# A change to a kernel

A Trainium2 kernel in raw Bass. Each change is traced through the code before it is run; then its result is given, and at the end why.

## The inputs

From the reference program:

~~~python
kernel_name = 'mk_adj_resnorm_d4_adj_r2_ce3f48'
~~~

The reference program's inputs, by name, type and shape:

~~~text
x: float32 [5120, 64]
adj: float32 [5120, 5120]
L0_gnn_W_u: float32 [64, 64]
L0_gnn_diag_u: float32 [2048]
L0_gnn_par_u: float32 [2]
L0_gnn_W_i: float32 [64, 64]
L0_gnn_diag_i: float32 [3072]
L0_gnn_par_i: float32 [2]
L0_gnn_ln_gamma: float32 [64]
L0_gnn_ln_beta: float32 [64]
L2_gnn_W: float32 [128, 64]
L2_gnn_b: float32 [64]
L3_gnn_weight: float32 [4, 64, 64]
L3_gnn_bias: float32 [64]
~~~

## The kernel

This version passes the check below. Parts that the changes do not touch are left out, as marked.

~~~python
from contextlib import ExitStack
import concourse.bass as bass
from concourse import mybir
F32 = mybir.dt.float32
ALU = mybir.AluOpType
ACT = mybir.ActivationFunctionType
AX = mybir.AxisListType
P = 128
LN_EPS = 1e-5
L2_EPS = 1e-12
def build(nc, x, adj, w_u, diag_u, par_u, w_i, diag_i, par_i, gamma, beta, l2_w, l2_b, l3_w, l3_b, out):
    N, F = x.shape
    BLK = 512
    NB = N // BLK
    TB = BLK // P
    NT = N // P
    UB = diag_u.shape[0] // BLK
    UT = UB * TB
    SWEEPS = 6
    HEAD = (0,) + (SWEEPS - 1) * (2,)
    SLOW_ENDS = (1, 2)
    QUICK_ENDS = (3, 4)
    LATE_HEAD = 2
    REACH = 12
    HOLD, HELD = (3, 5), 3
    HT = TB // 2
    RING, NAT, NAT_FAR = 12, 6, 2
    SLOTS, BASE_SLOT = 16, 16
    BLOCKS = NB * NB
    COLUMN = NB // 2
    LATE = 8
    assert NB % 2 == 0 and RING >= NB + 2 and RING + NAT - NAT_FAR == SLOTS
    at_dram = nc.dram_tensor("a_transposed", [NB, NB, P, TB * BLK], F32, kind="Internal").ap()
    a_blocks = adj.rearrange("(t p) j -> p t j", p=P)
    x_rows = x.rearrange("(t p) f -> p t f", p=P)
    out_rows = out.rearrange("(t p) f -> p t f", p=P)
    ctx = ExitStack()
    with ctx:
        def sb(name, shape, dt=F32):
            return ctx.enter_context(nc.sbuf_tensor(name, shape, dt))
        def pb(name):
            return ctx.enter_context(nc.psum_tensor(name, [P, BLK], F32))
        def sem(name):
            return ctx.enter_context(nc.semaphore(name))
        blk = sb("blk", [P, SLOTS, TB, BLK])
        rows = sb("rows", [P, NT, F])
        part = sb("part", [P, N])
        row_part = sb("row_part", [P, NT, NB])
        inv_deg = sb("inv_deg", [P, NT])
        u_rows = sb("u_rows", [P, TB, F])
        u_turned = sb("u_turned", [P, BLK])
        x_turned = u_turned[0:F, :]
        ta, tb_, tc, centred = (sb(f"temp{k}", [P, TB, F]) for k in range(4))
        stats = sb("stats", [P, TB, nc.vector.BN_STATS_DIM])
        mean_var = sb("mean_var", [P, TB, nc.vector.BN_AGGR_DIM])
        row_sum = sb("row_sum", [P, TB])
        power_in = sb("power_in", [P, TB])
        power_out = sb("power_out", [P, TB])
        ident = sb("ident", [P, P])
        ident2 = sb("ident2", [P, F])
        w0 = sb("w0", [P, 2, F])
        first_copy = sb("first_copy", [P, 1])
        w2x = sb("w2x", [P, 2, F])
        w3x = sb("w3x", [P, 3, F])
        x_close = sb("x_close", [P, TB, F])
        u_last = x_close
        twice = sb("twice", [P, 2, F])
        wide = sb("wide", [P, 2, 2, F])
        diag_flat = sb("diag_flat", [NT, P])
        diag = sb("diag", [P, NT])
        par = sb("par", [P, 2, 2])
        par_prod = sb("par_prod", [P, 2])
        vec = sb("vec", [P, 4, F])
        minus_half = sb("minus_half", [P, TB])
        with nc.sbuf_tensor("nat_far", [P, NAT_FAR, TB, BLK], F32) as nat_far, \
                nc.sbuf_tensor("e", [P, NT, F], F32) as e_rows:
            pass
        vectors = sb("vectors", [P, NT, 2, F])
        with nc.sbuf_tensor("early_blk", [P, TB, BLK], F32) as early_blk:
            pass
        base = sb("base", [P, NT, F])
# ... lines 82 to 111 left out
        e_ready = sem("e_ready")
        nat_loaded = [sem(f"nat_loaded{k}") for k in range(NAT)]
        quarter_loaded = [sem(f"quarter_loaded{c}") for c in range(TB - 1)]
        nat_summed = sem("nat_summed")
        u_added = sem("u_added")
        u_copied = sem("u_copied")
        u_back = sem("u_back")
        u_ready = sem("u_ready")
        turned = sem("turned")
        at_evacuated = sem("at_evacuated")
        at_stored = [sem(f"at_stored{k}") for k in range(RING)]
        multiplied = sem("multiplied")
        h_added = sem("h_added")
        last_h_done = sem("last_h_done")
        hy_ready = sem("hy_ready")
        raw_loaded = [sem(f"raw_loaded{k}") for k in range(SLOTS + 1)]
        block_done = sem("block_done")
        own_copied = sem("own_copied")
        kept = sem("kept")
        own_added = sem("own_added")
        last_added = sem("last_added")
        y_added = sem("y_added")
        y_back = sem("y_back")
        y_used = sem("y_used")
        var_ready = sem("var_ready")
        pow_ready = sem("pow_ready")
        rows_ready = sem("rows_ready")
        out_ready = sem("out_ready")
        stored = sem("stored")
        block = ctx.enter_context(nc.Block())
        N_CONSTS, N_WEIGHTS = 4, 22
        N_ROOTS = 6 * NB
        BASES = (1, 2)
        def at(s, r):
            return NB - 1 - r if s % 2 == 0 else r
        BOTH, END, BEGIN, LAST = range(4)
        SPLIT = 4
        blocks = []
        after, mid, ahead = {}, {}, {}
        def then(what, s, r, where=None):
            after.setdefault(len(blocks), []).append((what, s, r))
            if where is not None:
                where.setdefault(len(blocks), []).append((what, s, r))
        for s in range(SWEEPS):
            head = HEAD[s]
            if s == SWEEPS - 1:
                for r in range(head + 1, NB):
                    blocks += [(s, r, q, END) for q in range(r)]
                    then("turn", s, r, mid)
                break
            if s == 0:
                for r in range(NB - 1):
                    blocks += [(s, r, q, BEGIN) for q in range(r + 1)]
                    then("keep", s, r)
                blocks += [(s, NB - 1, q, BEGIN) for q in range(NB - 1)]
            else:
                def diagonal(rows):
                    for r in rows:
                        blocks.append((s, r, r, BEGIN))
                        then("keep", s, r)
                for c in range(head):
                    diagonal([c])
                    blocks += [(s, r, c, BEGIN) for r in range(c + 1, head + 1)]
                    if c == 0 and s == LATE_HEAD:
                        then("turn", s, head, ahead)
                late = [head]
                for r in range(head + 1, NB - 1 if s in SLOW_ENDS else NB):
                    blocks += [(s, r, q, BOTH) for q in range(r - 1)]
                    if r % 2 == 1 and head + 2 < r < NB - 1:
                        diagonal(late)
                        late = []
                    blocks += [(s, r, r - 1, BOTH)]
                    then("turn", s, r, mid)
                    late.append(r)
                if s in SLOW_ENDS:
# ... lines 187 to 190 left out
                    blocks += [(s, r, q, LAST) for q in range(whole, r)]
                    then("turn", s, r, mid)
                    blocks += [(s, r, q, BEGIN) for q in range(whole, r)]
                    diagonal([r - 1])
# ... lines 195 to 200 left out
            then("keep", s, NB - 1)
            then("turn", s + 1, 0, mid)
            blocks += [(s + 1, r, 0, END) for r in range(1, after_head + 1)]
            blocks += second if s in (0, 1) else []
            for r in range(1, after_head + (0 if s + 1 == LATE_HEAD else 1)):
                then("turn", s + 1, r, ahead if s + 1 < SWEEPS - 1 else mid)
        both_at = {(s, r): b for b, events in after.items() for what, s, r in events if what == "both"}
        turn_at = {(s, r): b for b, events in after.items() for what, s, r in events if what == "turn"}
        for s in BASES:
            for r in range(NB):
                if r < 4:
                    b = turn_at[s, 4] + 1 + 2 * r
                elif r < NB - 2:
                    b = turn_at[s, r + 1] + 3
                elif r == NB - 2:
                    b = turn_at[s, NB - 1]
                else:
# ... lines 218 to 221 left out
                events = after.setdefault(b + 1, [])
                if ("turn", s + 1, 0) in events:
                    events.insert(events.index(("turn", s + 1, 0)), ("base", s, r))
                else:
                    events.append(("base", s, r))
        group = [(("both", "both", "own", "last")[which], s, r) for s, r, q, which in blocks]
        def opens(b):
            return group[b] not in group[:b]
        def closes(b):
            return group[b] not in group[b + 1:]
        in_both = [(s, r) for s in range(1, SWEEPS - 1) for r in range(HEAD[s] + 1, NB)]
        def n_kept(s, r):
            return sum(k <= (s, r) for k in in_both)
        def nat_slot(n):
            return RING + n % NAT if n % NAT < NAT - NAT_FAR else None
        def nat(n):
            return nat_far[:, n % NAT - (NAT - NAT_FAR)] if nat_slot(n) is None else blk[:, nat_slot(n)]
        left_turned = {n % RING: n for n in range(BLOCKS - RING, BLOCKS)}
        left_nat = {nat_slot(n): n for n in range(BLOCKS - NAT, BLOCKS) if nat_slot(n) is not None}
        spans, span_of = [[(i, NB - 1), []] for i in range(NB)], []
        for b, (s, r, q, which) in enumerate(blocks):
            key = at(s, r), at(s, q)
            found = [n for n in range(len(spans)) if spans[n][0] == key
                     and (n < NB and not spans[n][1]
                          or spans[n][1] and (b - spans[n][1][-1] <= REACH or s in HOLD and q < r <= HELD))]
            if found:
                spans[found[-1]][1].append(b)
# ... lines 249 to 254 left out
        last_use[BASE_SLOT] = -BLOCKS
        first_base = min(b for b, events in after.items() for what, s, r in events if what == "base")
        for slot in range(SLOTS):
            if slot in left_nat:
                last_use[slot] = left_nat[slot] - 2 * BLOCKS
            elif left_turned[slot] < BLOCKS - NB:
                last_use[slot] = left_turned[slot] - BLOCKS
            else:
# ... lines 263 to 265 left out
        for key, its in spans[NB:]:
            slot = min(range(SLOTS + (its[-1] < first_base)), key=lambda n: last_use[n])
            assert last_use[slot] < its[0]
            slot_of.append(slot)
# ... lines 270 to 272 left out
        def raw(slot):
            return early_blk[:, :, :] if slot == BASE_SLOT else blk[:, slot]
        def half(k):
            return slice(k % 2 * F, (k % 2 + 1) * F)
        def y_parts(s, r):
            return slice(0, P) if s == SWEEPS - 1 or r <= HEAD[s] else half(s - 1)
        @block.sync
        def _(sp):
            for n in range(BLOCKS):
                j, i = divmod(n, NB)
                if n >= NAT:
                    sp.wait_ge(turned, TB * (n - NAT + 1))
                    sp.wait_ge(u_added, n - NAT + 1)
                    sp.wait_ge(nat_summed, n - NAT + 1)
                if n == 0:
                    for c in range(TB - 1):
                        sp.dma_start(nat(0)[:, c, :], a_blocks[:, c, 0:BLK]).then_inc(quarter_loaded[c], 16)
                    sp.dma_start(nat(0)[:, TB - 1, :], a_blocks[:, TB - 1, 0:BLK]).then_inc(nat_loaded[0], 16)
                else:
                    sp.dma_start(nat(n), a_blocks[:, i * TB:(i + 1) * TB, j * BLK:(j + 1) * BLK])\
                        .then_inc(nat_loaded[n % NAT], 16)
                if n < NB:
                    tiles = slice(n * TB, (n + 1) * TB)
                    sp.dma_start(rows[:, tiles, :], x_rows[:, tiles, :]).then_inc(x_loaded[n], 16)
            n_there = [0] * RING
            def wait_stored(n):
                if n_there[n % RING] < n // RING + 1:
                    n_there[n % RING] = n // RING + 1
                    sp.wait_ge(at_stored[n % RING], 16 * n_there[n % RING])
            for (i, j), slot, b in loads:
                wait_stored(NB * j + i)
                if slot < RING:
                    wait_stored(left_turned[slot])
                if b >= 0:
                    sp.wait_ge(block_done, b + 1)
                elif slot == BASE_SLOT:
                    sp.wait_ge(u_added, BLOCKS)
                elif slot < RING:
                    sp.wait_ge(multiplied, left_turned[slot] + 1)
                else:
                    sp.wait_ge(turned, TB * (left_nat[slot] + 1))
                    sp.wait_ge(u_added, left_nat[slot] + 1)
                    sp.wait_ge(nat_summed, left_nat[slot] + 1)
                sp.dma_start(raw(slot).rearrange("p t n -> p (t n)"), at_dram[i, j])\
                    .then_inc(raw_loaded[slot], 16)
            for r in range(NB):
                sp.wait_ge(out_ready, r + 1)
                i = at(SWEEPS - 1, r)
                sp.dma_start(out_rows[:, i * TB:(i + 1) * TB, :], rows[:, i * TB:(i + 1) * TB, :])\
                    .then_inc(stored, 16)
            sp.wait_ge(stored, 16 * NB)
        @block.gpsimd
        def _(pool):
            nc.gpsimd.memset(ident[:, :], 0.0).then_inc(ident_ready, 1)
            pool.wait_ge(ident_ready, 1)
            nc.gpsimd.affine_select(out=ident[:, :], in_=ident[:, :], compare_op=ALU.not_equal, fill=1.0,
                                    base=0, pattern=[[-1, P]], channel_multiplier=1).then_inc(ident_ready, 1)
            with pool.Fori(0, N_ROOTS) as n:
                pool.wait_ge(var_ready, n + 1)
                nc.gpsimd.tensor_tensor(power_out[:, :], power_in[:, :], minus_half[:, :], ALU.pow)\
                    .then_inc(pow_ready, 1)
        @block.scalar
        def _(act):
            def const(dst, src, loaded=consts_loaded):
                act.dma_start(dst, src).then_inc(loaded, 16)
            const(diag_flat[0:UT, :], diag_u.rearrange("(t p) -> t p", p=P))
            const(diag_flat[UT:NT, :], diag_i.rearrange("(t p) -> t p", p=P))
            for h in range(2):
                const(w0[half(h), 0, :], w_u)
            const(par[:, 0, :], par_u.partition_broadcast(P), par_loaded)
            const(par[:, 1, :], par_i.partition_broadcast(P), par_loaded)
            act.wait_ge(ident_ready, 2)
            nc.scalar.activation(first_copy[:, :], ident[:, 0:1], ACT.Copy)
            def load_rows_of_l0():
                for k, v in enumerate((gamma, beta, l2_b, l3_b)):
                    const(vec[:, k, :], v.partition_broadcast(P), weights_loaded)
            def load_x_weights():
                for h in range(2):
                    const(w2x[half(h), 0, :], l2_w[0:F, :], weights_loaded)
                    const(w2x[half(h), 1, :], l2_w[F:2 * F, :], weights_loaded)
                    const(w3x[half(h), 0, :], l3_w[0], weights_loaded)
                    const(w3x[half(h), 1, :], l3_w[3], weights_loaded)
                    const(w3x[half(h), 2, :], l3_w[2], weights_loaded)
            def load_turn_weights():
                for h in range(2):
                    const(twice[half(h), 0, :], l2_w[F:2 * F, :], weights_loaded)
                    const(twice[half(h), 1, :], l3_w[3], weights_loaded)
                    for k in range(2):
                        const(wide[half(h), k, 1, :], l3_w[k + 1], weights_loaded)
            def store(n):
                j, i = divmod(n, NB)
                act.wait_ge(at_evacuated, TB * (n + 1))
                act.dma_start(at_dram[i, j], blk[:, n % RING].rearrange("p t n -> p (t n)"))\
                    .then_inc(at_stored[n % RING], 16)
            def n_stored(n):
                return max(0, n + 1 - max(0, LATE - n // NB))
            for n in range(BLOCKS):
                if n >= RING:
                    act.wait_ge(multiplied, n - RING + 1)
                    act.wait_ge(at_stored[n % RING], 16 * (n // RING))
                for t in range(TB):
                    act.wait_ge(turned, TB * n + t + 1)
                    nc.scalar.activation(blk[:, n % RING, t, :], ps_t[t][:, :], ACT.Copy)\
                        .then_inc(at_evacuated, 1)
                    if t == 0 and n % 2 == 1:
                        for k in range(n_stored(n - 2), n_stored(n)):
                            if k < n:
                                store(k)
                if n % 2 == 1 and n_stored(n) == n + 1:
                    store(n)
                if n == 0:
                    for h in range(2):
                        const(w0[half(h), 1, :], w_i, w_i_loaded)
                if n == NB + 1:
                    load_rows_of_l0()
                if n == NB + 5:
                    load_x_weights()
                if n == NB + 9:
                    load_turn_weights()
            def keep_own(b, s, r):
                act.wait_ge(block_done, b)
                act.wait_ge(y_back, NB * s + r + 1)
                i = at(s, r)
                parts = half(s - 1) if (s, r) in in_both else slice(0, P)
                nc.scalar.activation(part[parts, i * BLK:(i + 1) * BLK], ps_own[s == 0][r % 2][parts, :],
                                     ACT.Copy).then_inc(own_copied, 1)
            for b in sorted(after):
                for what, s, r in after[b]:
                    if what == "keep":
                        keep_own(b, s, r)
                    if what == "copy_x":
                        m = NB * (s - BASES[0]) + r
                        act.wait_ge(rows_ready, NB * s + r + 1)
                        nc.scalar.activation(x_close[:, :, :],
                                             vectors[:, at(s, r) * TB:(at(s, r) + 1) * TB, s % 2, :],
                                             ACT.Copy).then_inc(x_closed, 1)
                        if m > 0:
                            act.wait_ge(xw_ready, NB * s + r)
                        act.wait_ge(xt_ready, NB * s + r + 1)
                        nc.scalar.activation(u_turned[:, 0:HT * P], ps_xt[:, 0:HT * P], ACT.Copy)\
                            .then_inc(xt_copied, 1)
        @block.tensor
        def _(pe):
            pe.wait_ge(ident_ready, 2)
            def turn_diag():
                pe.wait_ge(consts_loaded, 16 * N_CONSTS)
                pe.matmul(diag_in, diag_flat[:, :], ident[0:NT, 0:NT], start=True, stop=True)\
                    .then_inc(diag_turned, 1)
            def turn_x_in(i):
                pe.wait_ge(x_loaded[i], 16)
                if i > 1:
                    pe.wait_ge(xw_used, i - 1)
                for u in range(HT):
                    mm = pe.transpose(ps_h[i % 2][:, u * P:(u + 1) * P],
                                      rows[:, i * TB + 2 * u:i * TB + 2 * u + 2, :].rearrange("p t f -> p (t f)"),
                                      ident[:, :])
                mm.then_inc(xt_ready, 1)
            def times_w(i):
                pe.wait_ge(xt_copied, i + 1)
                if i > 0:
                    pe.wait_ge(xw_used, i)
                pe.wait_ge(w_i_loaded if i >= UB else consts_loaded, 32 if i >= UB else 16 * N_CONSTS)
                for t in range(TB):
                    xw_t = (xw_even if t % 2 == 0 else xw_odd[i % 2])[:, t // 2, :]
                    mm = pe.matmul(xw_t, x_in_turned[i % 2][half(t), t // 2 * P:(t // 2 + 1) * P],
                                   w0[half(t), int(i >= UB), :], start=True, stop=True)
                mm.then_inc(xw_ready, 1)
            def turn_block(n):
                pe.wait_ge(nat_loaded[n % NAT], 16 * (n // NAT + 1))
                for t in range(TB):
                    if n > 0:
                        pe.wait_ge(at_evacuated, TB * (n - 1) + t + 1)
                    for c in range(TB):
                        mm = pe.transpose(ps_t[t][:, c * P:(c + 1) * P], nat(n)[:, c, t * P:(t + 1) * P],
                                          ident[:, :])
                    mm.then_inc(turned, 1)
            def turn_first():
                for c in range(TB):
                    if c < TB - 1:
                        pe.wait_ge(quarter_loaded[c], 16)
                    else:
                        pe.wait_ge(nat_loaded[0], 16)
                    for t in range(TB):
                        mm = pe.transpose(ps_t[t][:, c * P:(c + 1) * P], nat(0)[:, c, t * P:(t + 1) * P], ident[:, :])
                        if c == TB - 1:
                            mm.then_inc(turned, 1)
            def u_part(n):
                j, i = divmod(n, NB)
                pe.wait_ge(nat_loaded[n % NAT], 16 * (n // NAT + 1))
                if j == 0:
                    pe.wait_ge(e_ready, i + 1)
                elif j > 1 and i == 0:
                    pe.wait_ge(u_ready, j - 1)
                for c in range(TB):
                    mm = pe.matmul(ps_u[j % 2][half(c), :], e_rows[:, i * TB + c, :], nat(n)[:, c, :],
                                   start=i == 0 and c < 2, stop=i == NB - 1 and c >= TB - 2)
                mm.then_inc(u_added, 1)
            def u_turn_back(j):
                pe.wait_ge(u_copied, j + 1)
                for t in range(TB):
                    mm = pe.transpose(ps_u[j % 2][:, t * P:(t + 1) * P], u_turned[:, t * P:(t + 1) * P], ident[:, :])
                mm.then_inc(u_back, 1)
            def h_part(n):
                pe.wait_ge(u_ready, n // NB + 1)
                pe.wait_ge(at_evacuated, TB * (n + 1))
                if n > 1:
                    pe.wait_ge(h_added, n - 1)
                for t in range(TB):
                    mm = pe.matmul(ps_h[n % 2][half(t), :], u_rows[:, t, :], blk[:, n % RING, t, :],
                                   start=t < 2, stop=t >= TB - 2)
                mm.then_inc(multiplied, 1)
            for k in range(16):
                pe.transpose(ps_h[1][:, k % TB * P:(k % TB + 1) * P], ident[:, :], ident[:, :])
# ... lines 486 to 510 left out
            TURN = (None, as_it_is, twice[:, 0, :], wide[:, 0].rearrange("p k f -> p (k f)"),
                    wide[:, 1].rearrange("p k f -> p (k f)"), None)
            def turn(s, r):
                i, n = at(s, r), NB * s + r
                if r > 0:
# ... lines 516 to 523 left out
                if s in (1, SWEEPS - 1):
                    for t in range(TB):
                        mm = pe.transpose(ps_t[n % 2][:, t * P:(t + 1) * P],
                                          part[:, i * BLK + t * P:i * BLK + (t + 1) * P], ident[:, :])
                    mm.then_inc(y_back, 1)
                    return
                dst = yw_wide[n % 2] if s in (3, 4) else yw[n % 2][0]
                for t in range(TB):
                    mm = pe.matmul(dst[:, t, :], part[:, i * BLK + t * P:i * BLK + (t + 1) * P],
                                   TURN[s], start=True, stop=True)
                mm.then_inc(y_back, 1)
            def turn_x(s, r):
                m = NB * (s - BASES[0]) + r
                pe.wait_ge(x_closed, m + 1)
                if m > 0:
                    pe.wait_ge(xt_copied, NB * s + r)
                    pe.wait_ge(xw_used, NB * s + r)
                else:
                    pe.wait_ge(own_copied, NB)
                for u in range(HT):
                    mm = pe.transpose(ps_xt[:, u * P:(u + 1) * P],
                                      x_close[:, 2 * u:2 * u + 2, :].rearrange("p t f -> p (t f)"), ident[:, :])
                mm.then_inc(xt_ready, 1)
            def times_x(s, r):
                pe.wait_ge(xt_copied, NB * s + r + 1)
                weights = (w2x if s == 1 else w3x)[:, 0:2, :].rearrange("p k f -> p (k f)")
                for t in range(TB):
                    mm = pe.matmul(xw[t % 2][:, t // 2, :],
                                   u_turned[half(t), t // 2 * P:(t // 2 + 1) * P],
                                   weights[half(t)], start=True, stop=True)
                mm.then_inc(xw_ready, 1)
            DO = {"turn": turn, "turn_x": turn_x, "times_x": times_x}
            def multiply_block(b):
# ... lines 557 to 589 left out
                for t in range(TB):
# ... lines 591 to 602 left out
                    mm = pe.matmul(acc, left, tiles[:, t, :], start=first, stop=last)
                mm.then_inc(block_done, 1)
            def last_h_part(e):
                if e < 2:
                    pe.wait_ge(h_added, BLOCKS - NB + e - 1)
                elif e >= len(ps_last_h):
                    pe.wait_ge(hy_ready, e - len(ps_last_h) + 1)
                for t in range(TB):
                    mm = pe.matmul(ps_last_h[e % len(ps_last_h)][half(t), :], u_last[:, t, :],
                                   blk[:, (BLOCKS - 1 - e) % RING, t, :],
                                   start=t < 2, stop=t >= TB - 2)
                mm.then_inc(last_h_done, 1)
            row_0 = [[b for b in range(len(blocks)) if blocks[b][0] == 0 and blocks[b][1] == r]
                     for r in range(NB - 2)]
            pe.wait_ge(at_evacuated, TB * BLOCKS)
            last_h_part(0)
            for e in range(NB):
# ... lines 620 to 623 left out
                for t in range(TB):
                    mm = pe.transpose(ps_t[e % 2][:, t * P:(t + 1) * P],
                                      part[:, i * BLK + t * P:i * BLK + (t + 1) * P], ident[:, :])
                mm.then_inc(y_back, 1)
                for k in range(1 if e == 0 else e + 4, min(e + 5, NB)):
                    last_h_part(k)
# ... lines 630 to 636 left out
        def _(dve):
            V = nc.vector
# ... lines 639 to 641 left out
            def by_pairs(t):
                return t[:, :, :].rearrange("p (t k) f -> p k t f", k=2)
            def copy_x_in(i):
                dve.wait_ge(xt_ready, i + 1)
                if i > 1:
                    dve.wait_ge(xw_ready, i - 1)
                V.tensor_copy(x_in_turned[i % 2], ps_h[i % 2][:, 0:HT * P]).then_inc(xt_copied, 1)
            def make_e(i):
                tiles = slice(i * TB, (i + 1) * TB)
                dve.wait_ge(xw_ready, i + 1)
                diag_i = diag[:, tiles].rearrange("p (t k) -> p k t", k=2)
                for k in range(2):
                    V.tensor_tensor(by_pairs(ta)[:, k], (xw_even, xw_odd[i % 2])[k],
                                    diag_i[:, k].unsqueeze(2).broadcast_to([P, HT, F]), ALU.mult)
                dve.drain().then_inc(xw_used, 1)
                V.tensor_tensor(e_rows[:, tiles, :], rows[:, tiles, :], ta[:, :, :], ALU.add).then_inc(e_ready, 1)
                dve.drain()
            def add_h(n):
                cols = slice(n % NB * BLK, (n % NB + 1) * BLK)
                dve.wait_ge(multiplied, n + 1)
                if n < NB:
                    V.tensor_copy(part[:, cols], ps_h[n % 2][:, :]).then_inc(h_added, 1)
                else:
                    V.tensor_tensor(part[:, cols], part[:, cols], ps_h[n % 2][:, :], ALU.add)\
                        .then_inc(h_added, 1)
            def copy_u(j):
                dve.wait_ge(u_added, NB * (j + 1))
                V.tensor_copy(u_turned[:, :], ps_u[j % 2][:, :]).then_inc(u_copied, 1)
            def copy_u_rows(j):
                dve.wait_ge(u_back, j + 1)
                V.reduce_sum((u_rows if j < NB - 1 else u_last)[:, :, :], back_halves[j % 2], AX.X).then_inc(u_ready, 1)
            def sum_rows(n):
                j, i = divmod(n, NB)
                dve.wait_ge(nat_loaded[n % NAT], 16 * (n // NAT + 1))
                V.reduce_sum(row_part[:, i * TB:(i + 1) * TB, j], nat(n), AX.X).then_inc(nat_summed, 1)
            def double_x(i):
                dve.wait_ge(weights_loaded, 16 * N_WEIGHTS)
                x_i = rows[:, i * TB:(i + 1) * TB, :]
                V.scalar_tensor_tensor(out=x_i, in0=x_i, scalar=2.0,
                                       in1=vec[:, 1, :].unsqueeze(1).broadcast_to([P, TB, F]),
                                       op0=ALU.mult, op1=ALU.add)
# ... lines 683 to 714 left out
            roots = [0]
            def ask_root():
                dve.drain().then_inc(var_ready, 1)
                roots[0] += 1
                return roots[0]
            def over_rows(v):
                return v.unsqueeze(2).broadcast_to([P, TB, F])
            def vec_rows(k):
                return vec[:, k, :].unsqueeze(1).broadcast_to([P, TB, F])
            def rows_of(t, i):
                return t[:, i * TB:(i + 1) * TB]
            def vectors_of(k, i):
                return rows_of(vectors, i)[:, :, k % 2, :]
            def moments(src):
                for t in range(TB):
                    V.bn_stats(stats[:, t, :], src[:, t, :])
                dve.drain()
                for t in range(TB):
                    V.bn_aggr(mean_var[:, t, :], stats[:, t, :])
                dve.drain()
            def norm(src, dst, meanwhile=None):
                moments(src)
                V.tensor_scalar(power_in[:, :], mean_var[:, :, 1], LN_EPS, None, ALU.add)
                asked = ask_root()
                V.tensor_tensor(centred[:, :, :], src[:, :, :], over_rows(mean_var[:, :, 0]), ALU.subtract)
                dve.drain()
                if meanwhile is not None:
                    meanwhile()
                dve.wait_ge(pow_ready, asked)
                V.tensor_tensor(dst, centred[:, :, :], over_rows(power_out[:, :]), ALU.mult)
            def times_plus(dst, left, by_row, right):
                for t in range(TB):
                    V.scalar_tensor_tensor(out=dst[:, t, :], in0=left[:, t, :], scalar=by_row[:, t:t + 1],
                                           in1=right[:, t, :], op0=ALU.mult, op1=ALU.add)
            def end_l0(i, n, meanwhile=None, soon=None):
                x_i = rows_of(rows, i)
                dve.wait_ge(y_back, n + 1)
# ... lines 752 to 759 left out
                dve.drain()
                dve.wait_ge(pow_ready, asked)
                times_plus(ta, tb_, power_out, x_i)
                dve.drain()
                norm(ta, vectors_of(0, i), meanwhile)
                dve.drain().then_inc(rows_ready, 1)
            def end_l1(i, n, meanwhile=None, soon=None):
                x_i = vectors_of(0, i)
                V.tensor_scalar(tb_[:, :, :], x_i, 0.9, 1.0, ALU.mult, ALU.add)
                dve.wait_ge(y_back, n + 1)
                V.reduce_sum(tc[:, :, :], y_halves[n % 2], AX.X)
                dve.drain().then_inc(y_used, 1)
                V.scalar_tensor_tensor(out=ta[:, :, :], in0=tc[:, :, :], scalar=0.01, in1=x_i,
                                       op0=ALU.mult, op1=ALU.mult)
                dve.drain()
                V.reduce_sum(row_sum[:, :], ta[:, :, :], AX.X)
                dve.drain()
                V.tensor_tensor(ta[:, :, :], tb_[:, :, :], over_rows(row_sum[:, :]), ALU.subtract)
                dve.drain()
                if soon is not None:
                    soon()
                norm(ta, vectors_of(1, i), meanwhile)
                dve.drain().then_inc(rows_ready, 1)
            def base_l2(i, n):
                dve.wait_ge(xw_ready, n + 1)
                deg_i = rows_of(inv_deg, i).rearrange("p (t k) -> p k t", k=2)
                for k in range(2):
                    V.tensor_tensor(by_pairs(ta)[:, k], xw[k][:, :, F:2 * F],
                                    deg_i[:, k].unsqueeze(2).broadcast_to([P, HT, F]), ALU.mult)
                    V.tensor_tensor(by_pairs(tb_)[:, k], xw[k][:, :, 0:F],
                                    vec[:, 2, :].unsqueeze(1).broadcast_to([P, HT, F]), ALU.add)
                dve.drain().then_inc(xw_used, 1)
                V.tensor_tensor(rows_of(base, i), ta[:, :, :], tb_[:, :, :], ALU.add)
                dve.drain()
            def end_l2(i, n, meanwhile=None, soon=None, at_last=None):
                x_i = vectors_of(1, i)
                dve.wait_ge(y_back, n + 1)
                times_plus(tb_, yw[n % 2][0], rows_of(inv_deg, i), rows_of(base, i))
                dve.drain().then_inc(y_used, 1)
                V.scalar_tensor_tensor(out=ta[:, :, :], in0=tb_[:, :, :], scalar=0.0, in1=tb_[:, :, :],
                                       op0=ALU.max, op1=ALU.mult)
                dve.drain()
                V.reduce_sum(row_sum[:, :], ta[:, :, :], AX.X)
                dve.drain()
                V.tensor_scalar(power_in[:, :], row_sum[:, :], L2_EPS * L2_EPS, None, ALU.max)
                asked = ask_root()
                V.tensor_scalar(tc[:, :, :], tb_[:, :, :], 0.0, None, ALU.max)
                dve.drain()
                if soon is not None:
                    soon()
                if meanwhile is not None:
                    meanwhile()
                dve.wait_ge(pow_ready, asked)
                times_plus(tb_, tc, power_out, x_i)
                dve.drain()
                norm(tb_, vectors_of(2, i), at_last)
                dve.drain().then_inc(rows_ready, 1)
            def base_l3(i, n):
                dve.wait_ge(xw_ready, n + 1)
                for k in range(2):
                    V.tensor_tensor(by_pairs(ta)[:, k], xw[k][:, :, 0:F],
                                    vec[:, 3, :].unsqueeze(1).broadcast_to([P, HT, F]), ALU.add)
                    V.tensor_copy(by_pairs(rows_of(rows, i))[:, k], xw[k][:, :, F:2 * F])
                dve.drain().then_inc(xw_used, 1)
                V.tensor_tensor(rows_of(base, i), ta[:, :, :], vectors_of(2, i), ALU.add)
                dve.drain()
            def end_t1(i, n, meanwhile=None, soon=None):
                dve.wait_ge(y_back, n + 1)
                V.tensor_copy(vectors_of(3, i), yw[n % 2][0]).then_inc(rows_ready, 1)
                V.tensor_tensor(rows_of(base, i), yw[n % 2][1], rows_of(base, i), ALU.add)
                dve.drain().then_inc(y_used, 1)
            def end_t2(i, n, meanwhile=None, soon=None):
                total = rows_of(base, i)
                dve.wait_ge(y_back, n + 1)
                V.scalar_tensor_tensor(out=vectors_of(4, i), in0=yw[n % 2][0], scalar=2.0, in1=rows_of(rows, i),
                                       op0=ALU.mult, op1=ALU.subtract).then_inc(rows_ready, 1)
                V.scalar_tensor_tensor(out=total, in0=yw[n % 2][1], scalar=2.0, in1=total,
                                       op0=ALU.mult, op1=ALU.add)
                dve.drain().then_inc(y_used, 1)
            def end_l3(i, n, meanwhile=None, soon=None):
                dve.wait_ge(y_back, n + 1)
                V.reduce_sum(tc[:, :, :], y_halves[n % 2], AX.X)
                dve.drain().then_inc(y_used, 1)
                V.scalar_tensor_tensor(out=ta[:, :, :], in0=tc[:, :, :], scalar=2.0, in1=rows_of(base, i),
                                       op0=ALU.mult, op1=ALU.add)
                dve.drain()
                norm(ta, rows_of(rows, i), meanwhile)
                dve.drain().then_inc(out_ready, 1)
            ENDS = (None, end_l1, end_l2, end_t1, end_t2, end_l3)
            def add_last_h(e):
                cols = slice((NB - 1 - e) * BLK, (NB - e) * BLK)
                dve.wait_ge(last_h_done, e + 1)
                V.tensor_tensor(part[:, cols], part[:, cols], ps_last_h[e % len(ps_last_h)][:, :], ALU.add)
                dve.drain().then_inc(hy_ready, 1)
            def add_ahead(e):
                for k in range(1 if e == 0 else e + 2, min(e + 3, NB)):
                    add_last_h(k)
            add_last_h(0)
            for e in range(NB):
                end_l0(NB - 1 - e, e, lambda: add_ahead(e))
            V.reduce_sum(inv_deg[:, :], row_part[:, :, :], AX.X)
            V.tensor_tensor(w3x[:, 0, :], w3x[:, 0, :], w3x[:, 2, :], ALU.subtract)
            V.tensor_tensor(wide[:, 0, 1, :], wide[:, 0, 1, :], twice[:, 1, :], ALU.subtract)
            V.tensor_copy(wide[:, 0, 0, :], ident2[:, :])
            V.tensor_copy(wide[:, 1, 0, :], twice[:, 1, :])
            dve.drain()
            V.tensor_scalar(inv_deg[:, :], inv_deg[:, :], 1.0, 1.0, ALU.add, ALU.max)
            dve.drain()
            V.reciprocal(inv_deg[:, :], inv_deg[:, :])
            dve.drain()
            head_at = {(s, r): b + 1 for b, (s, r, q, which) in enumerate(blocks)
                       if which == END and r <= HEAD[s] and closes(b)}
            def add_y(s, r):
                i = at(s, r)
                if r <= HEAD[s]:
                    dve.wait_ge(block_done, head_at[s, r])
                else:
                    dve.wait_ge(block_done, both_at[s, r] if (s, r) in both_at else turn_at[s, r])
                dve.wait_ge(own_copied, NB * s - r)
                if n_kept(s - 1, NB - 1 - r) > 0:
                    dve.wait_ge(own_added, n_kept(s - 1, NB - 1 - r))
                cols, parts = slice(i * BLK, (i + 1) * BLK), y_parts(s, r)
                V.tensor_tensor(part[parts, cols], part[parts, cols], ps_both[r % 2][parts, :], ALU.add)\
                    .then_inc(y_added, 1)
            def add_last(s, r):
                cols = slice(at(s, r) * BLK, (at(s, r) + 1) * BLK)
                dve.wait_ge(y_added, (NB - 1) * (s - 1) + r)
                dve.wait_ge(block_done, turn_at[s, r])
                V.tensor_tensor(part[:, cols], part[:, cols], ps_both[(r + 1) % 2][:, :], ALU.add)\
                    .then_inc(last_added, 1)
            keep_at = {(s, r): b for b, events in after.items() for what, s, r in events if what == "keep"}
            def keep_both(s, r):
                cols, parts = slice(at(s, r) * BLK, (at(s, r) + 1) * BLK), half(s)
                dve.wait_ge(y_back, NB * s + r + 1)
                V.tensor_copy(part[parts, cols], ps_both[r % 2][parts, :]).then_inc(kept, 1)
            def add_own(s, r):
                cols, parts = slice(at(s, r) * BLK, (at(s, r) + 1) * BLK), half(s)
                dve.wait_ge(kept, n_kept(s, r))
                dve.wait_ge(block_done, keep_at[s, r])
                V.tensor_tensor(part[parts, cols], part[parts, cols], ps_own[0][r % 2][parts, :], ALU.add)\
                    .then_inc(own_added, 1)
            done_early = [(SWEEPS - 1, 3), (SWEEPS - 1, 4)]
            for b in sorted(after):
                for what, s, r in after[b]:
                    i, n = at(s, r), NB * s + r
                    if what == "keep" and (s, r) in in_both:
                        add_own(s, r)
                    if what == "both":
                        add_y(s, r)
                    if what == "base":
                        (base_l2 if s == 1 else base_l3)(i, n)
                    if what == "turn":
                        early = range(1, HEAD[s] + 1)
                        def first_rows():
                            for k in early:
                                add_y(s, k)
                        if (s, r) in both_at:
                            add_last(s, r)
                        elif r > 0 and r not in early and (s, r) not in done_early:
                            add_y(s, r)
                        if r == 0 and s in QUICK_ENDS:
                            ENDS[s](i, n)
                            first_rows()
                        elif r == 0 and s == SWEEPS - 1:
                            first_rows()
                            ENDS[s](i, n)
                        elif s == SWEEPS - 1 and r == 2:
                            add_y(s, 3)
                            ENDS[s](i, n)
                        elif s == SWEEPS - 1 and r == 3:
                            ENDS[s](i, n, lambda: add_y(SWEEPS - 1, 4))
                        elif s == LATE_HEAD and r == 0:
                            ENDS[s](i, n, lambda: add_y(LATE_HEAD, 1), at_last=lambda: add_y(LATE_HEAD, 2))
                        else:
                            ENDS[s](i, n, first_rows if r == 0 else None)
                        if (s, r) in in_both:
                            keep_both(s, r)
_INS = ["x", "adj", "L0_gnn_W_u", "L0_gnn_diag_u", "L0_gnn_par_u", "L0_gnn_W_i", "L0_gnn_diag_i", "L0_gnn_par_i",
        "L0_gnn_ln_gamma", "L0_gnn_ln_beta", "L2_gnn_W", "L2_gnn_b", "L3_gnn_weight", "L3_gnn_bias"]
def kernel(**inputs):
    import numpy as np
    import concourse.bacc as bacc
    from concourse.bass_utils import run_bass_kernel_spmd
    nc = bacc.Bacc("TRN2", target_bir_lowering=False, num_devices=1)
    arrays, args = {}, []
    for name in _INS:
        a = np.ascontiguousarray(inputs[name])
        arrays[f"in_{name}"] = a
        args.append(nc.dram_tensor(f"in_{name}", a.shape, mybir.dt.from_np(a.dtype), kind="ExternalInput").ap())
    out = nc.dram_tensor("out_0", arrays["in_x"].shape, F32, kind="ExternalOutput").ap()
    build(nc, *args, out)
    r = run_bass_kernel_spmd(nc, [arrays], core_ids=[0])
    return r.results[0]["out_0"]
~~~

## The check

Each version is built for the chip and then run in the instruction-level simulator with its race detector on. The run must end, and the outputs must be finite and agree with the reference within bounds. A version can fail by a data race, a semaphore race, a deadlock, NaN or inf, wrong values, a read of memory that it has not written, or a refusal by the build. The simulator fills memory that was never written with NaN and refuses most reads of bytes that still belong to an earlier tile.

## Change 1, to the kernel above

~~~diff
--- before.py
+++ after.py
@@ -51,6 +51,7 @@
         u_turned = sb("u_turned", [P, BLK])
         x_turned = u_turned[0:F, :]
         ta, tb_, tc, centred = (sb(f"temp{k}", [P, TB, F]) for k in range(4))
+        out_rows_centred = [centred, tb_]
         stats = sb("stats", [P, TB, nc.vector.BN_STATS_DIM])
         mean_var = sb("mean_var", [P, TB, nc.vector.BN_AGGR_DIM])
         row_sum = sb("row_sum", [P, TB])
@@ -136,6 +137,8 @@
         var_ready = sem("var_ready")
         pow_ready = sem("pow_ready")
         rows_ready = sem("rows_ready")
+        out_centred = sem("out_centred")
+        out_scaled = sem("out_scaled")
         out_ready = sem("out_ready")
         stored = sem("stored")
         block = ctx.enter_context(nc.Block())
@@ -316,7 +319,10 @@
                 sp.dma_start(raw(slot).rearrange("p t n -> p (t n)"), at_dram[i, j])\
                     .then_inc(raw_loaded[slot], 16)
             for r in range(NB):
-                sp.wait_ge(out_ready, r + 1)
+                if r < NB - 1:
+                    sp.wait_ge(out_scaled, r + 1)
+                else:
+                    sp.wait_ge(out_ready, 1)
                 i = at(SWEEPS - 1, r)
                 sp.dma_start(out_rows[:, i * TB:(i + 1) * TB, :], rows[:, i * TB:(i + 1) * TB, :])\
                     .then_inc(stored, 16)
@@ -396,10 +402,20 @@
                 parts = half(s - 1) if (s, r) in in_both else slice(0, P)
                 nc.scalar.activation(part[parts, i * BLK:(i + 1) * BLK], ps_own[s == 0][r % 2][parts, :],
                                      ACT.Copy).then_inc(own_copied, 1)
+            def scale_out(r):
+                i = at(SWEEPS - 1, r)
+                act.wait_ge(out_centred, r + 1)
+                act.wait_ge(pow_ready, N_ROOTS - NB + r + 1)
+                for t in range(TB):
+                    mm = nc.scalar.activation(rows[:, i * TB + t, :], out_rows_centred[r % 2][:, t, :], ACT.Copy,
+                                              scale=power_out[:, t:t + 1])
+                mm.then_inc(out_scaled, 1)
             for b in sorted(after):
                 for what, s, r in after[b]:
                     if what == "keep":
                         keep_own(b, s, r)
+                    if what == "turn" and s == SWEEPS - 1 and r < NB - 1:
+                        scale_out(r)
                     if what == "copy_x":
                         m = NB * (s - BASES[0]) + r
                         act.wait_ge(rows_ready, NB * s + r + 1)
@@ -843,8 +859,19 @@
                 V.scalar_tensor_tensor(out=ta[:, :, :], in0=tc[:, :, :], scalar=2.0, in1=rows_of(base, i),
                                        op0=ALU.mult, op1=ALU.add)
                 dve.drain()
-                norm(ta, rows_of(rows, i), meanwhile)
-                dve.drain().then_inc(out_ready, 1)
+                if n == NB * SWEEPS - 1:
+                    dve.wait_ge(out_scaled, NB - 1)
+                    norm(ta, rows_of(rows, i), meanwhile)
+                    dve.drain().then_inc(out_ready, 1)
+                    return
+                r = n - NB * (SWEEPS - 1)
+                moments(ta)
+                if r > 0:
+                    dve.wait_ge(out_scaled, r)
+                V.tensor_scalar(power_in[:, :], mean_var[:, :, 1], LN_EPS, None, ALU.add)
+                ask_root()
+                V.tensor_tensor(out_rows_centred[r % 2][:, :, :], ta[:, :, :], over_rows(mean_var[:, :, 0]), ALU.subtract)
+                dve.drain().then_inc(out_centred, 1)
             ENDS = (None, end_l1, end_l2, end_t1, end_t2, end_l3)
             def add_last_h(e):
                 cols = slice((NB - 1 - e) * BLK, (NB - e) * BLK)
@@ -898,7 +925,7 @@
                 dve.wait_ge(block_done, keep_at[s, r])
                 V.tensor_tensor(part[parts, cols], part[parts, cols], ps_own[0][r % 2][parts, :], ALU.add)\
                     .then_inc(own_added, 1)
-            done_early = [(SWEEPS - 1, 3), (SWEEPS - 1, 4)]
+            done_early = [(SWEEPS - 1, 3)]
             for b in sorted(after):
                 for what, s, r in after[b]:
                     i, n = at(s, r), NB * s + r
@@ -926,8 +953,6 @@
                         elif s == SWEEPS - 1 and r == 2:
                             add_y(s, 3)
                             ENDS[s](i, n)
-                        elif s == SWEEPS - 1 and r == 3:
-                            ENDS[s](i, n, lambda: add_y(SWEEPS - 1, 4))
                         elif s == LATE_HEAD and r == 0:
                             ENDS[s](i, n, lambda: add_y(LATE_HEAD, 1), at_last=lambda: add_y(LATE_HEAD, 2))
                         else:
~~~

### Trace

1. Hunks in order.
 - `out_rows_centred = [centred, tb_]`: a list over two existing SBUF tensors, no new bytes.
 - Two semaphores, `out_centred` and `out_scaled`.
 - sync: the store of row r waits on `out_scaled >= r + 1` for r < NB-1, and on `out_ready >= 1` for the last.
 - scalar: `scale_out(r)` reads `out_rows_centred[r % 2]` and `power_out`, writes `rows`, increments `out_scaled`; it is called on each "turn" event of sweep 5 with r < NB-1.
 - vector: `end_l3` splits. The last row keeps `norm`; other rows write `power_in`, ask the root, centre into the alternating buffer, and increment `out_centred`.
 - `done_early` loses (5, 4), and the r == 3 branch with its lambda goes.

2. Names and space. `centred` and `tb_` are bound on the line above the list, both [P, TB, F] F32. No SBUF is added. The printed semaphore lists are 6 + 3 + 12 + 17, plus `x_loaded` and some tens of single ones. Two more stay far from 256.

3. Root numbering. `scale_out` waits for `pow_ready >= N_ROOTS - NB + r + 1`, that is 5*NB + r + 1. `end_l1` asks one root per row and `end_l2` two (its own and `norm`). `end_t1` and `end_t2` ask none, and `end_l3` asks one. `end_l0` is partly left out, but it shows one `asked` wait plus a `norm`, and Pool's loop of 6*NB fits 2+1+2+0+0+1. In the new `end_l3` each of the NB-1 early rows still calls `ask_root()` once and the last calls it in `norm`. Row 0 is therefore root 5*NB + 1, row 1 is 5*NB + 2, and the last row's `asked` is 6*NB. The counts match.

4. Can Pool overwrite `power_out` while ScalarE reads it? For row 1, VectorE does `dve.wait_ge(out_scaled, 1)` before `V.tensor_scalar(power_in...)` and before `ask_root()`. Pool's next root needs `var_ready` = 5*NB + 2, which comes after that wait. Row 4 waits for 4; the last row waits for NB-1 before `norm`. Every overwrite thus follows the scaling of the previous row.

5. Can VectorE overwrite `power_in` while Pool reads it, now that `pow_ready` is not waited on by VectorE? `out_scaled` reaches r only after ScalarE passed `pow_ready` for row r-1, so Pool's read is over by then. For row 0 the preceding root was waited for by `norm` in `end_l2` with `dve.wait_ge(pow_ready, asked)`. Both cases are ordered.

6. The centred buffers. Row 0 uses `centred`, row 1 `tb_`, row 2 `centred` again. Row 2 writes after `out_scaled >= 2`, when rows 0 and 1 are both scaled. NB is even, so row NB-2 uses `centred`, which `norm` of the last row also writes; `dve.wait_ge(out_scaled, NB - 1)` stands before that `norm`. Earlier VectorE uses of `tb_` and `centred` are closed by drains. `end_l3` writes only `tc` and `ta` before its wait, and ScalarE reads neither.

7. VectorE reads after writes. `ta` is drained before `moments(ta)`; `moments` ends in a drain before `mean_var` is read; `ask_root` drains before `var_ready`; `dve.drain().then_inc(out_centred, 1)` follows the subtraction. The Trainium skill's VectorE page warns that back-to-back dependent operations may read stale data, and no such bare pair is present. The subtraction does not depend on `power_in`.

8. `scale_out` issues four activations and only the last carries `out_scaled`. Does that increment cover the first three? They write disjoint [P, F] pieces of `rows`. The Trainium skill's PSUM page states that ScalarE's queue is strict FIFO and that an engine-attached update fires on completion. Its TensorE page likewise lists ACT as strict FIFO, unlike PE's partial reorder. The last activation's completion comes behind the first three, so neither the store nor the next `power_out` write overtakes them. A checker that demanded a drain here would be the residual doubt.

9. Operand legality. Input, output and scale are F32 in SBUF, on all 128 partitions; `power_out[:, t:t + 1]` is a [P, 1] per-partition scale. The ScalarE page of the Trainium skill allows scale as a per-partition pointer and computes func(scale * in + bias). `Copy` with no bias gives centred * power_out, the same product as `norm`.

10. `rows` access. `base_l3` wrote these tiles, and `end_t2` read them, on VectorE. ScalarE writes after `out_centred`, which follows those instructions. The last row is written by VectorE in its own tiles. No later `end_l3` reads `rows`; it reads `base`.

11. Stores. For r = 0 sync waits for `out_scaled >= 1`; for r = NB-2 it waits for NB-1, the total number of increments. The last waits for `out_ready >= 1`, incremented exactly once now, in the branch `n == NB * SWEEPS - 1`. Each semaphore has a single incrementing engine, in order, and nothing clears them.

12. Event order on ScalarE. Sweep 5 turns lie in `after` at r = 0..NB-1, in ascending order. `then("keep", s, NB - 1)` precedes `then("turn", s + 1, 0, mid)`, so all copies of sweep 4 are issued before `scale_out(0)`. The `add_y` waits on `own_copied` up to 5*NB - 1 before `end_l3(0)` do not depend on a blocked ScalarE. Sweep 5 has no keep, and bases belong to sweeps 1 and 2. `scale_out(r)` needs `out_centred` and the root, both requested by VectorE before its next `out_scaled` wait. No cycle arises between VectorE, Pool and ScalarE.

13. The removed early `add_y(5, 4)`. At r = 2, `add_y(s, 3)` still runs and r = 3 is still in `done_early`, so it is not repeated. At r = 4 the pair is no longer in the list, so `add_y(5, 4)` runs once before its `ENDS`. The order of `y_added` increments stays 1, 2, 3, 4, 5. With the lambda gone, does the later add create a cycle? `end_l3(3)` waits for `y_back` of row 3, whose transposes are placed mid in the first block after row 3, before row 4's own turn. `add_y(5, 4)` comes next and waits for row 4's blocks. The waits in `turn` and `multiply_block` are partly left out; the printed placement needs row 4's sum only after row 3's turn.

14. The dropped `meanwhile` in the non-last branch: does anything pass one? Row 0 of sweep 5 calls `first_rows()` and then `ENDS[s](i, n)`; the others reach `else` with None, so no add is lost.

15. Weighing. No fault was met. The riskiest new access is ScalarE's read of `power_out` against Pool's next root; it is closed by `dve.wait_ge(out_scaled, r)` ahead of the `power_in` write. Small doubts remain over the single increment for four activations and over the unseen PE waits. The forecast is that the version passes.

Verdict before the run: it passes the check (chance of passing: 88 in 100).

### Result

The version passed the check. It also gave the right result on a Trainium2 chip.

## Why change 1 passed

A near version failed with a data race:

~~~text
RaceCondition: Single-core race (core 0)
WRITE(power_in) without proper synchronization with prior op READ(power_in) which is Pool instruction #125, but this WRITE is only synchronized with Pool instructions through #123.
Prior Instruction I-1097 :  PL TensorTensor wait:S[var_ready]>=R[Pool_tmp_1094] out=[dt.float32@power_out_set:[[4, 128], [1, 4]]] in=[dt.float32@power_in_set:[[4, 128], [1, 4]], dt.float32@minus_half_set:[[4, 128], [1, 4]]] op=AluOpType.pow  update:S[pow_ready]++1
[cut]
~~~

From that version to this one:

~~~diff
--- before.py
+++ after.py
@@ -861,4 +861,5 @@
                 dve.drain()
                 if n == NB * SWEEPS - 1:
+                    dve.wait_ge(out_scaled, NB - 1)
                     norm(ta, rows_of(rows, i), meanwhile)
                     dve.drain().then_inc(out_ready, 1)
~~~

The easiest place to break is the last row of `end_l3`. The early rows no longer wait for `pow_ready` on VectorE; they only `ask_root()` and signal `out_centred`. `norm` on the last row would therefore write `power_in` while Pool may still read it for row NB-2.

`dve.wait_ge(out_scaled, NB - 1)` prevents this. Its last increment comes from `scale_out(NB - 2)`, which first passes `act.wait_ge(pow_ready, N_ROOTS - NB + r + 1)`, that is 6*NB - 1, so Pool's read is over.

The near version lacks only that line. Its message names WRITE(power_in) against the Pool `pow` that reads it. It says the write is ordered only through Pool #123, while the read is #125. Likely the write is the `tensor_scalar` in the last `norm`, and #125 is row NB-2's root. The last wait then in force is row NB-2's own `out_scaled >= NB - 2`, which covers row NB-3's root.

By the code, the same line also protects `centred`, since NB-2 is even and ScalarE reads it for that row, and `power_out`, which Pool's final root overwrites. The message reports a race on neither. The deciding rule, from the message and the code, is that a write must be ordered after another engine's earlier read of the same bytes. Rows 1 to NB-2 have `dve.wait_ge(out_scaled, r)`.

The trace in hindsight. The forecast was right. Steps 4, 5 and 6 together decided it: a wait on `out_scaled` stands before each sweep-5 write of `power_in` after row 0's, row 0 is ordered by the `pow_ready` wait in `end_l2`'s `norm`, and step 6 names `dve.wait_ge(out_scaled, NB - 1)` before the last `norm`.

Step 6 is false in "writes only `tc` and `ta` before its wait": on rows 1 to NB-2, `moments(ta)` also writes `stats` and `mean_var` first. ScalarE reads neither.

Step 14 is false in "the others reach `else` with None": row 2 takes `elif s == SWEEPS - 1 and r == 2`, which also passes no `meanwhile`.

Step 3 leaned on partly omitted `end_l0`, and step 13 on partly omitted `turn` and `multiply_block`. The simulator pass settles step 8's doubt that the checker might demand a drain after four activations, and step 13's doubt over the unseen PE waits in that run.

To carry over. When the second half of a row's work moves to another engine and the producer stops waiting for the helper's result, check that each later write of the shared scratch, the special last row included, waits for a signal that implies the helper's read is finished.
